# A change to a kernel

A Trainium2 kernel in Tile for eight cores. Each change is traced through the code before it is run; then its result is given, and at the end why.

## The inputs

From the reference program:

~~~python
kernel_name = 'mk_seq_postln_d1_jaxref_r4_1d5d1b'
~~~

The reference program's inputs, by name, type and shape, before any split over the cores:

~~~text
L0_attn_hidden_states: bfloat16 [4, 512, 512]
L0_attn_Wq: bfloat16 [512, 1024]
L0_attn_Wk: bfloat16 [512, 1024]
L0_attn_Wv: bfloat16 [512, 2048]
L0_attn_Wg: bfloat16 [512, 2048]
L0_attn_Ws: bfloat16 [512, 1024]
L0_attn_Wo: bfloat16 [2048, 512]
L0_attn_g_norm_weight: bfloat16 [128]
L0_ffn_U: bfloat16 [8, 512, 64]
L0_ffn_V: bfloat16 [8, 64, 512]
L0_ffn_W1: bfloat16 [512, 512]
L0_ffn_b1: bfloat16 [512]
L0_ffn_W2: bfloat16 [512, 8]
L0_ffn_b2: bfloat16 [8]
~~~

## The kernel

This version passes the check below.

~~~python
import functools
from concourse import bass, mybir
from concourse.kernels.custom_comms.operand import DstId, remote_transfer
from concourse.libnrt import (
    TRN2_NUM_CORES_PER_NODE,
    PhysicalAddress,
    get_dma_mask_from_physical,
    logical_to_physical_core_id,
)
from concourse.masks import make_identity
NODE = TRN2_NUM_CORES_PER_NODE
BF = mybir.dt.bfloat16
F32 = mybir.dt.float32
AF = mybir.ActivationFunctionType
ALU = mybir.AluOpType
AX = mybir.AxisListType
EMAX = 78962960182680.69
EMIN = 1.2664165549094176e-14
def input_shard_spec():
    return {"L0_attn_hidden_states": (("core_a", "core_b"), "hbm", None)}
@functools.cache
def pair_plan(node_id_4):
    phys_of = [
        logical_to_physical_core_id(lg, node_id_4, trn_type="TRN2") for lg in range(NODE)
    ]
    out = {}
    for lg, ps in enumerate(phys_of):
        pd = phys_of[lg ^ 1]
        out[ps] = (lg % 8, pd, get_dma_mask_from_physical(ps, pd))
    return tuple(out[p] for p in range(NODE))
@functools.cache
def root_plan(node_id_4):
    phys_of = [
        logical_to_physical_core_id(lg, node_id_4, trn_type="TRN2") for lg in range(NODE)
    ]
    out = {}
    for base in range(0, NODE, 8):
        root = phys_of[base]
        masks = [get_dma_mask_from_physical(phys_of[base + r], root) for r in range(8)]
        total = sum(bin(m).count("1") for m in masks[1:])
        for r in range(8):
            out[phys_of[base + r]] = (r, root, masks[r], total)
    return tuple(out[p] for p in range(NODE))
def kernel(tc, ins, outs):
    nc = tc.nc
    w = {k.replace("L0_attn_", "").replace("L0_ffn_", ""): v for k, v in ins.items()}
    out = outs[0]
    with (
        tc.sbuf_pool(name="sb", bufs=1) as sb,
        tc.sbuf_pool(name="wk", bufs=2) as wk,
        tc.psum_pool(name="ps", bufs=8) as pp,
    ):
        def P32(shape=(128, 512)):
            t = pp.tile(list(shape), F32, name="bank", tag="bank")
            return t
        def PBF():
            return pp.tile([128, 1024], BF, name="bankb", tag="bank")
        loads = []
        def load(o, i):
            ins_ = nc.sync.dma_start(out=o, in_=i)
            loads.append(ins_.ins)
            if len(loads) > 8:
                tc.add_manual_dep(
                    ins_.ins, loads[-4].name,
                    mybir.DependencyInfo(mybir.DependencyClass.Sync, mybir.DependencyReason.DATA), reason="load pacing")
        x = sb.tile([128, 2, 512], BF, name="x")
        xin = w["hidden_states"].rearrange("o t d -> (o t) d")
        for b in range(2):
            load(x[:, b, :], xin[b * 128 : (b + 1) * 128, :])
        def load_w(name, ncols, piece, first=False, tag=None, lo=0):
            t = sb.tile([128, 4, ncols], BF, name="w" + name, tag=tag or "w" + name)
            src = w[name].rearrange("(c p) n -> p c n", p=128)[:, :, lo : lo + ncols]
            for j in range(0, ncols, piece):
                if first and j == 0:
                    for c in range(4):
                        load(t[:, c, 0:piece], src[:, c, 0:piece])
                else:
                    load(t[:, :, j : j + piece], src[:, :, j : j + piece])
            return t
        ws = load_w("Ws", 1024, 512, first=True)
        wkk = load_w("Wk", 1024, 512)
        wq = load_w("Wq", 1024, 512)
        wv = load_w("Wv", 2048, 512)
        wgs = [load_w("Wg", 1024, 512, tag="wWs"), load_w("Wg", 1024, 512, tag="wWk", lo=1024)]
        vu = sb.tile([128, 2, 4, 512], BF, name="vu", tag="wWq")
        vin = vu[:, 0]
        uin = vu[:, 1].rearrange("p c (k r) -> p c k r", k=8)
        load(vin, w["V"].rearrange("(c k) r d -> (k r) c d", c=4))
        for c in range(4):
            load(uin[:, c], w["U"].rearrange("k (c p) r -> p c k r", p=128)[:, c])
        wo = sb.tile([128, 16, 512], BF, name="wo", tag="wWv")
        wos = w["Wo"].rearrange("(h p) n -> p h n", p=128)
        for j in range(0, 16, 4):
            load(wo[:, j : j + 4, :], wos[:, j : j + 4, :])
        w1 = load_w("W1", 512, 512)
        gn = sb.tile([128, 1], BF, name="gn")
        load(gn[:], w["g_norm_weight"].rearrange("(p o) -> p o", o=1))
        w2 = sb.tile([128, 4, 8], BF, name="w2")
        load(w2[:], w["W2"].rearrange("(c p) k -> p c k", p=128))
        b1 = sb.tile([128, 4], BF, name="b1")
        load(b1[:], w["b1"].rearrange("(c p) -> p c", p=128))
        b2 = sb.tile([128, 8], BF, name="b2")
        load(b2[:], w["b2"].rearrange("(o k) -> o k", o=1).to_broadcast([128, 8]))
        ident = sb.tile([128, 128], BF, name="ident")
        make_identity(nc, ident[:])
        ones = sb.tile([128, 128], BF, name="ones")
        nc.gpsimd.memset(ones[:], 1.0)
        tri = sb.tile([128, 128], BF, name="tri")
        nc.gpsimd.affine_select(
            tri[:], ones[:], pattern=[[1, 128]], compare_op=ALU.is_ge, fill=0.0, base=0, channel_multiplier=-1
        )
        half = sb.tile([128, 16], F32, name="half")
        nc.gpsimd.memset(half[:], -0.5)
        zeros = sb.tile([128, 1024], BF, name="zeros")
        nc.gpsimd.memset(zeros[:], 0.0)
        flip = [0]
        def evac(o, i, eng=None):
            if eng is None:
                eng = "v" if flip[0] % 2 == 0 else "s"
                flip[0] += 1
            if eng == "v":
                nc.vector.tensor_copy(o, i)
            else:
                nc.scalar.copy(o, i)
        mm = nc.tensor.matmul
        V, A_, G = nc.vector, nc.scalar, nc.gpsimd
        tri4 = tri[:, None, :].to_broadcast([128, 4, 128])
        def ts(b):
            return slice(b * 128, b * 128 + 128)
        xT = sb.tile([128, 4, 256], BF, name="xT")
        E = sb.tile([128, 2, 1024], BF, name="E")
        k = sb.tile([128, 2, 1024], BF, name="k")
        ET = sb.tile([128, 2, 8, 128], BF, name="ET")
        kT = sb.tile([128, 2, 8, 128], BF, name="kT")
        qT = sb.tile([128, 8, 256], BF, name="qT")
        v = sb.tile([128, 2, 2048], BF, name="v")
        sg = sb.tile([128, 2, 2048], BF, name="sg")
        Sa = sb.tile([128, 520], BF, name="Sa")
        Sva = sb.tile([128, 1024], BF, name="Sva")
        St = sb.tile([128, 520], BF, name="St")
        Svt = sb.tile([128, 1024], BF, name="Svt")
        R = sb.tile([128, 520], BF, name="R")
        Rv = sb.tile([128, 1024], BF, name="Rv")
        Tm = sb.tile([128, 512], BF, name="Tm")
        Dz = sb.tile([128, 8, 128], BF, name="Dz")
        rZ = sb.tile([128, 2, 1024], F32, name="rZ")
        Tvm = sb.tile([128, 1024], BF, name="Tvm")
        P = sb.tile([128, 2, 1024], BF, name="P")
        esum = sb.tile([128, 2, 16], F32, name="esum")
        us = sb.tile([128, 2, 16], F32, name="us")
        PT = sb.tile([128, 2, 8, 128], BF, name="PT")
        oT = sb.tile([128, 2, 16, 128], BF, name="oT")
        gnf = sb.tile([128, 1], F32, name="gnf")
        VT = sb.tile([128, 4, 512], BF, name="VT")
        UT = sb.tile([128, 4, 512], BF, name="UT")
        oa = sb.tile([128, 2, 512], BF, name="oa")
        every = [sb.tile([128, 8, 512], BF, name=f"every{b}") for b in range(2)]
        AT, WT, on, num, okt, et, mxt = {}, {}, {}, {}, {}, {}, {}
        def warm_up():
            ps = P32()
            for _ in range(28):
                mm(ps[:, 0:128], lhsT=ones[:], rhs=ones[:], start=True, stop=True)
        def x_t(b):
            pt = PBF()
            for c in range(4):
                nc.tensor.transpose(pt[:, c * 128 : (c + 1) * 128], x[:, b, c * 128 : (c + 1) * 128], ident[:])
            evac(xT[:, :, ts(b)], pt[:, 0:512].rearrange("p (c t) -> p c t", c=4), "v")
        def proj(wt, col, blocks):
            ps = [P32() for _ in blocks]
            for c in range(4):
                for i, b in enumerate(blocks):
                    mm(ps[i][:], lhsT=xT[:, c, ts(b)], rhs=wt[:, c, col : col + 512], start=(c == 0), stop=(c == 3))
            return ps
        def s_proj(hf):
            sl = slice(hf * 512, (hf + 1) * 512)
            for b, ps in enumerate(proj(ws, hf * 512, (0, 1))):
                raw = wk.tile([128, 512], BF, name="raw")
                A_.activation(raw[:], ps[:], AF.Exp)
                V.tensor_scalar(E[:, b, sl], raw[:], EMAX, EMIN, op0=ALU.min, op1=ALU.max)
        def k_proj(hf):
            for b, ps in enumerate(proj(wkk, hf * 512, (0, 1))):
                evac(k[:, b, hf * 512 : (hf + 1) * 512], ps[:], "s")
        def state_k():
            for b in range(2):
                ps = P32()
                for h in range(16):
                    p, r = divmod(h, 2)
                    mm(ps[r * 64 : r * 64 + 64, p * 64 : p * 64 + 64], lhsT=k[:, b, h * 64 : h * 64 + 64], rhs=E[:, b, h * 64 : h * 64 + 64], start=True, stop=True)
                if b == 0:
                    evac(Sa[:, 0:512], ps[:], "s")
                else:
                    V.tensor_tensor(St[:, 0:512], ps[:], Sa[:, 0:512], op=ALU.add)
            for b in range(2):
                ps = P32()
                for p in range(8):
                    mm(ps[:, p : p + 1], lhsT=E[:, b, p * 128 : p * 128 + 128], rhs=ones[:, 0:1], start=True, stop=True)
                if b == 0:
                    evac(Sa[:, 512:520], ps[:, 0:8], "s")
                else:
                    V.tensor_tensor(St[:, 512:520], ps[:, 0:8], Sa[:, 512:520], op=ALU.add)
        def transposes(src, dst, b):
            pt = PBF()
            for p in range(8):
                nc.tensor.transpose(pt[:, p * 128 : (p + 1) * 128], src[:, b, p * 128 : (p + 1) * 128], ident[:])
            evac(dst[:, b].rearrange("p a t -> p (a t)"), pt[:], "v")
        def q_proj(i, eng):
            ps = P32()
            for j in range(2):
                p = i * 2 + j
                for c in range(4):
                    mm(ps[:, j * 256 : j * 256 + 256], lhsT=wq[:, c, p * 128 : p * 128 + 128], rhs=xT[:, c, :], start=(c == 0), stop=(c == 3))
            evac(qT[:, i * 2 : i * 2 + 2, :].rearrange("p a t -> p (a t)"), ps[:], eng)
        def scores(dst, L, Rr, mode):
            for g in range(2):
                ps = [P32(), P32()]
                for j in range(4):
                    p = g * 4 + j
                    for r in range(2):
                        mm(ps[r][:, j * 128 : j * 128 + 128], lhsT=L(p)[r * 64 : r * 64 + 64], rhs=Rr(p)[r * 64 : r * 64 + 64], start=True, stop=True)
                for r in range(2):
                    o4 = dst[:].rearrange("p (a r) t -> p a r t", r=2)[:, g * 4 : g * 4 + 4, r, :]
                    if mode[r] == "v":
                        V.tensor_tensor(o4, ps[r][:].rearrange("p (a t) -> p a t", a=4), tri4, op=ALU.mult)
                    else:
                        rw = wk.tile([128, 4, 128], BF, name="rw")
                        A_.copy(rw[:].rearrange("p a t -> p (a t)"), ps[r][:])
                        G.affine_select(
                            o4, rw[:], pattern=[[0, 4], [1, 128]], compare_op=ALU.is_ge, fill=0.0, base=0, channel_multiplier=-1)
        def a_scores(b, mode):
            AT[b] = wk.tile([128, 16, 128], BF, name="sc", bufs=3)
            scores(AT[b], lambda p: kT[:, b, p, :], lambda p: qT[:, p, ts(b)], mode)
        def w_scores(b):
            WT[b] = wk.tile([128, 16, 128], BF, name="sc", bufs=3)
            scores(WT[b], lambda p: ET[:, b, p, :], lambda p: PT[:, b, p, :], "vs")
        def recv_k():
            for eng, c0 in ((V, 0), (G, 4)):
                eng.tensor_tensor(
                    Dz[:, c0 : c0 + 4, :], ident[:, None, :].to_broadcast([128, 4, 128]),
                    R[:, 512 + c0 : 516 + c0].rearrange("p (a o) -> p a o", o=1).to_broadcast([128, 4, 128]), op=ALU.mult)
            V.tensor_tensor(Tm[:], R[:, 0:512], Sa[:, 0:512], op=ALU.add)
        def recv_v():
            V.tensor_tensor(Tvm[:], Rv[:], Sva[:], op=ALU.add)
        def z_sums(b):
            Dz2 = Dz[:].rearrange("p a t -> p (a t)")
            for hf in range(2):
                sl = slice(hf * 512, hf * 512 + 512)
                ps = P32()
                mm(ps[:], lhsT=tri[:], rhs=E[:, b, sl], start=True, stop=False)
                if b == 1:
                    mm(ps[:], lhsT=ones[:], rhs=E[:, 0, sl], start=False, stop=False)
                mm(ps[:], lhsT=ones[:], rhs=Dz2[:, sl], start=False, stop=True)
                A_.activation(rZ[:, b, sl], ps[:], AF.Ln)
        def z_inv(b):
            A_.activation(rZ[:, b, :], rZ[:, b, :], AF.Exp, scale=-1.0)
        def numer(b):
            Sx = R if b == 0 else Tm
            nps = [P32(), P32()]
            for p in range(8):
                for r in range(2):
                    mm(nps[r][:, p * 64 : p * 64 + 64], lhsT=qT[r * 64 : r * 64 + 64, p, ts(b)], rhs=Sx[r * 64 : r * 64 + 64, p * 64 : p * 64 + 64], start=(p == 0), stop=False)
            for r in range(2):
                for p in range(8):
                    mm(nps[r][:, p * 64 : p * 64 + 64], lhsT=AT[b][:, 2 * p + r, :], rhs=E[:, b, (2 * p + r) * 64 : (2 * p + r) * 64 + 64], start=False, stop=(p == 7))
            num[b] = nps
            okt[b] = wk.tile([128, 8, 2, 64], F32, name="ok", bufs=1)
            et[b] = wk.tile([128, 8, 2, 64], BF, name="e", bufs=2)
            mxt[b] = wk.tile([128, 2, 8], F32, name="mx", bufs=2)
        def softmax(b, r):
            rz4 = rZ[:, b].rearrange("p (a r m) -> p a r m", r=2, m=64)
            P4 = P[:, b].rearrange("p (a r m) -> p a r m", r=2, m=64)
            ok, e, mx = okt[b], et[b], mxt[b]
            V.tensor_tensor(ok[:, :, r, :], num[b][r][:].rearrange("p (a m) -> p a m", m=64), rz4[:, :, r, :], op=ALU.mult)
            V.tensor_reduce(mx[:, r], ok[:, :, r, :], axis=AX.X, op=ALU.max)
            df = wk.tile([128, 8, 64], BF, name="df", bufs=2)
            V.tensor_tensor(df[:], ok[:, :, r, :], mx[:, r].rearrange("p (h o) -> p h o", o=1).to_broadcast([128, 8, 64]), op=ALU.subtract)
            A_.activation(e[:, :, r, :], df[:], AF.Exp, scale=0.125)
            G.tensor_tensor(P4[:, :, r, :], e[:, :, r, :], rz4[:, :, r, :], op=ALU.mult)
        def p_sum(b):
            V.tensor_reduce(esum[:, b], et[b][:].rearrange("p a r m -> p (a r) m"), axis=AX.X, op=ALU.add)
            V.scalar_tensor_tensor(us[:, b], esum[:, b], 128e-5, esum[:, b], op0=ALU.mult, op1=ALU.mult)
        def v_proj(qt, engs):
            for b, ps in enumerate(proj(wv, qt * 512, (0, 1))):
                evac(v[:, b, qt * 512 : (qt + 1) * 512], ps[:], engs[b])
        def state_v():
            for b in range(2):
                for hf in range(2):
                    ps = P32()
                    for h in range(hf * 8, hf * 8 + 8):
                        p, r = divmod(h - hf * 8, 2)
                        mm(ps[r * 64 : r * 64 + 64, p * 128 : p * 128 + 128], lhsT=E[:, b, h * 64 : h * 64 + 64], rhs=v[:, b, h * 128 : h * 128 + 128], start=True, stop=True)
                    sl = slice(hf * 512, 512 + hf * 512)
                    if b == 0:
                        evac(Sva[:, sl], ps[:], "s")
                    else:
                        V.tensor_tensor(Svt[:, sl], ps[:], Sva[:, sl], op=ALU.add)
        def gate(b, qt):
            (ps,) = proj(wgs[qt // 2], qt % 2 * 512, (b,))
            A_.activation(sg[:, b, qt * 512 : (qt + 1) * 512], ps[:], AF.Silu)
        def readout(b, g):
            if g == 0:
                on[b] = wk.tile([128, 16, 128], BF, name="on", bufs=2)
            Sx = Rv if b == 0 else Tvm
            ops = [P32(), P32()]
            for j in range(4):
                p = g * 4 + j
                for r in range(2):
                    mm(ops[r][:, j * 128 : j * 128 + 128], lhsT=PT[r * 64 : r * 64 + 64, b, p, :], rhs=Sx[r * 64 : r * 64 + 64, p * 128 : p * 128 + 128], start=(j == 0), stop=False)
            for r in range(2):
                for j in range(4):
                    h = (g * 4 + j) * 2 + r
                    mm(ops[r][:, j * 128 : j * 128 + 128], lhsT=WT[b][:, h, :], rhs=v[:, b, h * 128 : h * 128 + 128], start=False, stop=(j == 3))
            ss = wk.tile([128, 8], F32, name="ss")
            for r in range(2):
                for j in range(4):
                    sq = wk.tile([128, 128], BF, name="sq")
                    A_.activation(sq[:], ops[r][:, j * 128 : j * 128 + 128], AF.Square, accum_out=ss[:, 2 * j + r : 2 * j + r + 1])
            sp = wk.tile([128, 8], F32, name="sp")
            G.tensor_tensor(sp[:], ss[:], us[:, b, g * 8 : g * 8 + 8], op=ALU.add)
            rs = wk.tile([128, 8], F32, name="rs")
            G.tensor_tensor(rs[:], sp[:], half[:, 0:8], op=ALU.pow)
            for r in range(2):
                for j in range(4):
                    h = (g * 4 + j) * 2 + r
                    V.scalar_tensor_tensor(
                        on[b][:, h, :], ops[r][:, j * 128 : j * 128 + 128], rs[:, 2 * j + r : 2 * j + r + 1],
                        sg[:, b, h * 128 : h * 128 + 128], op0=ALU.mult, op1=ALU.mult)
        def o_t(b, g):
            pt = PBF()
            for j in range(8):
                nc.tensor.transpose(pt[:, j * 128 : (j + 1) * 128], on[b][:, g * 8 + j, :], ident[:])
            V.tensor_scalar(oT[:, b, g * 8 : g * 8 + 8, :].rearrange("p a t -> p (a t)"), pt[:], gnf[:], None, op0=ALU.mult)
        def layernorm(src, dst):
            st = wk.tile([128, 6], F32, name="st")
            mv = wk.tile([128, 2], F32, name="mv")
            V.bn_stats(st[:], src)
            V.bn_aggr(mv[:], st[:])
            ve = wk.tile([128, 1], F32, name="ve")
            G.tensor_scalar(ve[:], mv[:, 1:2], 1e-5, None, op0=ALU.add)
            rs = wk.tile([128, 1], F32, name="lrs")
            G.tensor_tensor(rs[:], ve[:], half[:, 0:1], op=ALU.pow)
            V.tensor_scalar(dst, src, mv[:, 0:1], rs[:], op0=ALU.subtract, op1=ALU.mult)
        def prep_uv(i):
            src, dst = ((vin, VT), (vu[:, 1], UT))[i // 2]
            g = i % 2
            pt = PBF()
            for j in range(2):
                for c in range(4):
                    nc.tensor.transpose(
                        pt[:, (j * 4 + c) * 128 : (j * 4 + c + 1) * 128],
                        src[:, c, (g * 2 + j) * 128 : (g * 2 + j + 1) * 128], ident[:])
            evac(dst[:, g * 2 : g * 2 + 2, :].rearrange("p a n -> p (a n)"), pt[:], "s")
        def out_proj(b):
            ps = P32()
            mm(ps[:], lhsT=ident[:], rhs=x[:, b, :], start=True, stop=False)
            for h in range(16):
                mm(ps[:], lhsT=oT[:, b, h, :], rhs=wo[:, h, :], start=False, stop=(h == 15))
            x1 = wk.tile([128, 512], BF, name="x1", bufs=2)
            layernorm(ps[:], x1[:])
            return x1
        def ffn_1(x1):
            pt = PBF()
            for c in range(4):
                nc.tensor.transpose(pt[:, c * 128 : (c + 1) * 128], x1[:, c * 128 : (c + 1) * 128], ident[:])
            x1T = wk.tile([128, 4, 128], BF, name="x1T", bufs=2)
            evac(x1T[:].rearrange("p c t -> p (c t)"), pt[:, 0:512], "v")
            hT = wk.tile([128, 4, 128], BF, name="hT", bufs=2)
            for i in range(2):
                hp = P32()
                for e in (2 * i, 2 * i + 1):
                    for c in range(4):
                        mm(hp[:, e % 2 * 128 : e % 2 * 128 + 128], lhsT=w1[:, c, e * 128 : e * 128 + 128], rhs=x1T[:, c, :], start=(c == 0), stop=(c == 3))
                for e in (2 * i, 2 * i + 1):
                    A_.activation(hT[:, e, :], hp[:, e % 2 * 128 : e % 2 * 128 + 128], AF.Relu, bias=b1[:, e : e + 1])
            vx = P32()
            for i in range(4):
                for c in range(4):
                    mm(vx[:, i * 128 : i * 128 + 128], lhsT=VT[:, c, i * 128 : i * 128 + 128], rhs=x1T[:, c, :], start=(c == 0), stop=(c == 3))
            lp = P32()
            mm(lp[:, 0:8], lhsT=ones[0:1, :], rhs=b2[0:1, :], start=True, stop=False)
            for e in range(4):
                mm(lp[:, 0:8], lhsT=hT[:, e, :], rhs=w2[:, e, :], start=False, stop=(e == 3))
            nmx = wk.tile([128, 1], F32, name="nmx")
            V.tensor_reduce(nmx[:], lp[:, 0:8], axis=AX.X, op=ALU.max, negate=True)
            ea = wk.tile([128, 8], F32, name="ea")
            es = wk.tile([128, 1], F32, name="es")
            A_.activation(ea[:], lp[:, 0:8], AF.Exp, bias=nmx[:], accum_out=es[:])
            vxs = wk.tile([128, 512], BF, name="vxs", bufs=2)
            evac(vxs[:], vx[:], "s")
            return vxs, ea, es
        def ffn_2(b, x1, vxs, ea, es):
            ri = wk.tile([128, 1], F32, name="ri")
            V.reciprocal(ri[:], es[:])
            al = wk.tile([128, 8], BF, name="al")
            V.tensor_scalar(al[:], ea[:], ri[:], None, op0=ALU.mult)
            fo = P32()
            mm(fo[:], lhsT=ident[:], rhs=x1[:], start=True, stop=False)
            ax = P32()
            for kk in range(8):
                c, o = divmod(kk, 2)
                mm(ax[o * 64 : o * 64 + 64, c * 128 : c * 128 + 128], lhsT=al[:, kk : kk + 1].to_broadcast([128, 64]), rhs=ident[:], start=True, stop=True)
            vT = wk.tile([128, 512], BF, name="vT", bufs=2)
            V.tensor_tensor(vT[:], ax[:], vxs[:], op=ALU.mult)
            for c in range(4):
                mm(fo[:], lhsT=vT[:, c * 128 : c * 128 + 128], rhs=UT[:, c, :], start=False, stop=(c == 3))
            layernorm(fo[:], oa[:, b, :])
        with (
            tc.collective(
                replica_groups=[list(range(8))], shared_outs=[R[:], Rv[:], every[0][:], every[1][:]], sems=4
            ) as cc,
            tc.manual_schedule(engines={
                mybir.EngineType.PE, mybir.EngineType.Activation, mybir.EngineType.DVE, mybir.EngineType.Pool}),
        ):
            same = pair_plan(0) == pair_plan(1) and root_plan(0) == root_plan(1)
            NARMS = NODE if same else 4 * NODE
            def to_partner(src, dst, sem, ns):
                for arm in tc.SwitchCoreId([mybir.EngineType.Pool], n=NARMS):
                    rank, pd, mask = pair_plan(arm.node_id_4 & 1)[arm.pa.phys]
                    pa = PhysicalAddress.from_phys(pd)
                    cc.remote_dma_fused([remote_transfer(
                        dst_ids=[DstId(rid=pa.rid, pnc=pa.pnc)], dma_engine_mask=mask, remote_sem=sem.sem,
                        src=src if rank % 2 == 0 else zeros[:, 0 : src.shape[1]], dst=dst)])
                    n = bin(mask).count("1")
                cc.wait_inc(sem, n, acquire=[dst], expected_ns=ns)
            def gather(b):
                ov = out.rearrange("b t d -> (b t) d").rearrange("(r c p) d -> c p r d", r=8, c=2)[b]
                sem = cc.sems[2 + b]
                for arm in tc.SwitchCoreId([mybir.EngineType.Pool, mybir.EngineType.SP], n=NARMS):
                    rank, root, mask, total = root_plan(arm.node_id_4 & 1)[arm.pa.phys]
                    if rank == 0:
                        nc.sync.dma_start(out=ov[:, 0, :], in_=oa[:, b, :])
                        cc.wait_inc(sem, total, acquire=[every[b][:]])
                        nc.sync.dma_start(out=ov[:, 1:8, :], in_=every[b][:, 1:8, :])
                    else:
                        pa = PhysicalAddress.from_phys(root)
                        cc.remote_dma_fused([remote_transfer(
                            dst_ids=[DstId(rid=pa.rid, pnc=pa.pnc)], dma_engine_mask=mask, remote_sem=sem.sem,
                            src=oa[:, b, :], dst=every[b][:, rank, :])])
            warm_up()
            x_t(0)
            x_t(1)
            s_proj(0)
            s_proj(1)
            k_proj(0)
            k_proj(1)
            state_k()
            to_partner(St[:], R[:], cc.sems[0], 5000)
            for b in range(2):
                transposes(k, kT, b)
            q_proj(0, "s")
            q_proj(1, "s")
            for b in range(2):
                transposes(E, ET, b)
            recv_k()
            z_sums(0)
            z_sums(1)
            z_inv(0)
            z_inv(1)
            q_proj(2, "v")
            q_proj(3, "v")
            a_scores(0, "vv")
            v_proj(0, "ss")
            numer(0)
            a_scores(1, "ss")
            softmax(0, 0)
            v_proj(1, "ss")
            numer(1)
            softmax(0, 1)
            v_proj(2, "ss")
            softmax(1, 0)
            v_proj(3, "ss")
            transposes(P, PT, 0)
            state_v()
            to_partner(Svt[:], Rv[:], cc.sems[1], 5000)
            softmax(1, 1)
            w_scores(0)
            gate(0, 0)
            p_sum(0)
            gate(0, 1)
            transposes(P, PT, 1)
            gate(0, 2)
            w_scores(1)
            gate(0, 3)
            p_sum(1)
            recv_v()
            V.tensor_scalar(gnf[:], gn[:], 128.0 ** 0.5, None, op0=ALU.mult)
            readout(0, 0)
            gate(1, 0)
            gate(1, 1)
            readout(0, 1)
            gate(1, 2)
            gate(1, 3)
            readout(1, 0)
            o_t(0, 0)
            prep_uv(0)
            prep_uv(1)
            o_t(0, 1)
            readout(1, 1)
            xa = out_proj(0)
            prep_uv(2)
            prep_uv(3)
            o_t(1, 0)
            o_t(1, 1)
            xb = out_proj(1)
            fa = ffn_1(xa)
            fb = ffn_1(xb)
            ffn_2(0, xa, *fa)
            gather(0)
            ffn_2(1, xb, *fb)
            gather(1)
~~~

## The check

Each version is built for the chip and then run in the instruction-level simulator with its race detector on. The run must end, and the outputs must be finite and agree with the reference within bounds. A version can fail by a data race, a semaphore race, a deadlock, NaN or inf, wrong values, a read of memory that it has not written, or a refusal by the build. The simulator fills memory that was never written with NaN and refuses most reads of bytes that still belong to an earlier tile. Tile gives a tile its slot at its first write; tiles of one tag take their slots in the order in which the code first writes them, while other ready work may be reordered; a deadlock over slots is found when the kernel is built.

## Change 1, to the kernel above

~~~diff
--- before.py
+++ after.py
@@ -198,11 +198,11 @@
                     evac(Sa[:, 512:520], ps[:, 0:8], "s")
                 else:
                     V.tensor_tensor(St[:, 512:520], ps[:, 0:8], Sa[:, 512:520], op=ALU.add)
-        def transposes(src, dst, b):
+        def transposes(src, dst, b, eng):
             pt = PBF()
             for p in range(8):
                 nc.tensor.transpose(pt[:, p * 128 : (p + 1) * 128], src[:, b, p * 128 : (p + 1) * 128], ident[:])
-            evac(dst[:, b].rearrange("p a t -> p (a t)"), pt[:], "v")
+            evac(dst[:, b].rearrange("p a t -> p (a t)"), pt[:], eng)
         def q_proj(i, eng):
             ps = P32()
             for j in range(2):
@@ -210,28 +210,29 @@
                 for c in range(4):
                     mm(ps[:, j * 256 : j * 256 + 256], lhsT=wq[:, c, p * 128 : p * 128 + 128], rhs=xT[:, c, :], start=(c == 0), stop=(c == 3))
             evac(qT[:, i * 2 : i * 2 + 2, :].rearrange("p a t -> p (a t)"), ps[:], eng)
-        def scores(dst, L, Rr, mode):
-            for g in range(2):
-                ps = [P32(), P32()]
-                for j in range(4):
-                    p = g * 4 + j
-                    for r in range(2):
-                        mm(ps[r][:, j * 128 : j * 128 + 128], lhsT=L(p)[r * 64 : r * 64 + 64], rhs=Rr(p)[r * 64 : r * 64 + 64], start=True, stop=True)
+        def scores(dst, L, Rr, g, mode):
+            ps = [P32(), P32()]
+            for j in range(4):
+                p = g * 4 + j
                 for r in range(2):
-                    o4 = dst[:].rearrange("p (a r) t -> p a r t", r=2)[:, g * 4 : g * 4 + 4, r, :]
-                    if mode[r] == "v":
-                        V.tensor_tensor(o4, ps[r][:].rearrange("p (a t) -> p a t", a=4), tri4, op=ALU.mult)
-                    else:
-                        rw = wk.tile([128, 4, 128], BF, name="rw")
-                        A_.copy(rw[:].rearrange("p a t -> p (a t)"), ps[r][:])
-                        G.affine_select(
-                            o4, rw[:], pattern=[[0, 4], [1, 128]], compare_op=ALU.is_ge, fill=0.0, base=0, channel_multiplier=-1)
-        def a_scores(b, mode):
-            AT[b] = wk.tile([128, 16, 128], BF, name="sc", bufs=3)
-            scores(AT[b], lambda p: kT[:, b, p, :], lambda p: qT[:, p, ts(b)], mode)
-        def w_scores(b):
-            WT[b] = wk.tile([128, 16, 128], BF, name="sc", bufs=3)
-            scores(WT[b], lambda p: ET[:, b, p, :], lambda p: PT[:, b, p, :], "vs")
+                    mm(ps[r][:, j * 128 : j * 128 + 128], lhsT=L(p)[r * 64 : r * 64 + 64], rhs=Rr(p)[r * 64 : r * 64 + 64], start=True, stop=True)
+            for r in range(2):
+                o4 = dst[:].rearrange("p (a r) t -> p a r t", r=2)[:, g * 4 : g * 4 + 4, r, :]
+                if mode[r] == "v":
+                    V.tensor_tensor(o4, ps[r][:].rearrange("p (a t) -> p a t", a=4), tri4, op=ALU.mult)
+                else:
+                    rw = wk.tile([128, 4, 128], BF, name="rw")
+                    A_.copy(rw[:].rearrange("p a t -> p (a t)"), ps[r][:])
+                    G.affine_select(
+                        o4, rw[:], pattern=[[0, 4], [1, 128]], compare_op=ALU.is_ge, fill=0.0, base=0, channel_multiplier=-1)
+        def a_scores(b, g, mode):
+            if g == 0:
+                AT[b] = wk.tile([128, 16, 128], BF, name="sc", bufs=3)
+            scores(AT[b], lambda p: kT[:, b, p, :], lambda p: qT[:, p, ts(b)], g, mode)
+        def w_scores(b, g, mode):
+            if g == 0:
+                WT[b] = wk.tile([128, 16, 128], BF, name="sc", bufs=3)
+            scores(WT[b], lambda p: ET[:, b, p, :], lambda p: PT[:, b, p, :], g, mode)
         def recv_k():
             for eng, c0 in ((V, 0), (G, 4)):
                 eng.tensor_tensor(
@@ -309,20 +310,19 @@
                 for j in range(4):
                     h = (g * 4 + j) * 2 + r
                     mm(ops[r][:, j * 128 : j * 128 + 128], lhsT=WT[b][:, h, :], rhs=v[:, b, h * 128 : h * 128 + 128], start=False, stop=(j == 3))
-            ss = wk.tile([128, 8], F32, name="ss")
             for r in range(2):
+                ss = wk.tile([128, 4], F32, name="ss")
                 for j in range(4):
                     sq = wk.tile([128, 128], BF, name="sq")
-                    A_.activation(sq[:], ops[r][:, j * 128 : j * 128 + 128], AF.Square, accum_out=ss[:, 2 * j + r : 2 * j + r + 1])
-            sp = wk.tile([128, 8], F32, name="sp")
-            G.tensor_tensor(sp[:], ss[:], us[:, b, g * 8 : g * 8 + 8], op=ALU.add)
-            rs = wk.tile([128, 8], F32, name="rs")
-            G.tensor_tensor(rs[:], sp[:], half[:, 0:8], op=ALU.pow)
-            for r in range(2):
+                    A_.activation(sq[:], ops[r][:, j * 128 : j * 128 + 128], AF.Square, accum_out=ss[:, j : j + 1])
+                sp = wk.tile([128, 4], F32, name="sp")
+                G.tensor_tensor(sp[:], ss[:], us[:, b].rearrange("p (a r) -> p a r", r=2)[:, g * 4 : g * 4 + 4, r], op=ALU.add)
+                rs = wk.tile([128, 4], F32, name="rs")
+                G.tensor_tensor(rs[:], sp[:], half[:, 0:4], op=ALU.pow)
                 for j in range(4):
                     h = (g * 4 + j) * 2 + r
                     V.scalar_tensor_tensor(
-                        on[b][:, h, :], ops[r][:, j * 128 : j * 128 + 128], rs[:, 2 * j + r : 2 * j + r + 1],
+                        on[b][:, h, :], ops[r][:, j * 128 : j * 128 + 128], rs[:, j : j + 1],
                         sg[:, b, h * 128 : h * 128 + 128], op0=ALU.mult, op1=ALU.mult)
         def o_t(b, g):
             pt = PBF()
@@ -349,60 +349,67 @@
                         pt[:, (j * 4 + c) * 128 : (j * 4 + c + 1) * 128],
                         src[:, c, (g * 2 + j) * 128 : (g * 2 + j + 1) * 128], ident[:])
             evac(dst[:, g * 2 : g * 2 + 2, :].rearrange("p a n -> p (a n)"), pt[:], "s")
-        def out_proj(b):
-            ps = P32()
-            mm(ps[:], lhsT=ident[:], rhs=x[:, b, :], start=True, stop=False)
-            for h in range(16):
-                mm(ps[:], lhsT=oT[:, b, h, :], rhs=wo[:, h, :], start=False, stop=(h == 15))
-            x1 = wk.tile([128, 512], BF, name="x1", bufs=2)
-            layernorm(ps[:], x1[:])
-            return x1
-        def ffn_1(x1):
+        po, x1, x1T, hT, vxs, ea, es, al, vT, fo = {}, {}, {}, {}, {}, {}, {}, {}, {}, {}
+        def out_proj(b, g):
+            if g == 0:
+                po[b] = P32()
+                mm(po[b][:], lhsT=ident[:], rhs=x[:, b, :], start=True, stop=False)
+            for h in range(g * 8, g * 8 + 8):
+                mm(po[b][:], lhsT=oT[:, b, h, :], rhs=wo[:, h, :], start=False, stop=(h == 15))
+        def norm_1(b):
+            x1[b] = wk.tile([128, 512], BF, name="x1", bufs=2)
+            layernorm(po[b][:], x1[b][:])
+        def x1_t(b):
             pt = PBF()
             for c in range(4):
-                nc.tensor.transpose(pt[:, c * 128 : (c + 1) * 128], x1[:, c * 128 : (c + 1) * 128], ident[:])
-            x1T = wk.tile([128, 4, 128], BF, name="x1T", bufs=2)
-            evac(x1T[:].rearrange("p c t -> p (c t)"), pt[:, 0:512], "v")
-            hT = wk.tile([128, 4, 128], BF, name="hT", bufs=2)
+                nc.tensor.transpose(pt[:, c * 128 : (c + 1) * 128], x1[b][:, c * 128 : (c + 1) * 128], ident[:])
+            x1T[b] = wk.tile([128, 4, 128], BF, name="x1T", bufs=2)
+            evac(x1T[b][:].rearrange("p c t -> p (c t)"), pt[:, 0:512], "v")
+        def ffn_h(b):
+            hT[b] = wk.tile([128, 4, 128], BF, name="hT", bufs=2)
             for i in range(2):
                 hp = P32()
                 for e in (2 * i, 2 * i + 1):
                     for c in range(4):
-                        mm(hp[:, e % 2 * 128 : e % 2 * 128 + 128], lhsT=w1[:, c, e * 128 : e * 128 + 128], rhs=x1T[:, c, :], start=(c == 0), stop=(c == 3))
+                        mm(hp[:, e % 2 * 128 : e % 2 * 128 + 128], lhsT=w1[:, c, e * 128 : e * 128 + 128], rhs=x1T[b][:, c, :], start=(c == 0), stop=(c == 3))
                 for e in (2 * i, 2 * i + 1):
-                    A_.activation(hT[:, e, :], hp[:, e % 2 * 128 : e % 2 * 128 + 128], AF.Relu, bias=b1[:, e : e + 1])
+                    A_.activation(hT[b][:, e, :], hp[:, e % 2 * 128 : e % 2 * 128 + 128], AF.Relu, bias=b1[:, e : e + 1])
+        def ffn_v(b):
             vx = P32()
             for i in range(4):
                 for c in range(4):
-                    mm(vx[:, i * 128 : i * 128 + 128], lhsT=VT[:, c, i * 128 : i * 128 + 128], rhs=x1T[:, c, :], start=(c == 0), stop=(c == 3))
+                    mm(vx[:, i * 128 : i * 128 + 128], lhsT=VT[:, c, i * 128 : i * 128 + 128], rhs=x1T[b][:, c, :], start=(c == 0), stop=(c == 3))
+            vxs[b] = wk.tile([128, 512], BF, name="vxs", bufs=2)
+            evac(vxs[b][:], vx[:], "s")
+        def router(b):
             lp = P32()
             mm(lp[:, 0:8], lhsT=ones[0:1, :], rhs=b2[0:1, :], start=True, stop=False)
             for e in range(4):
-                mm(lp[:, 0:8], lhsT=hT[:, e, :], rhs=w2[:, e, :], start=False, stop=(e == 3))
+                mm(lp[:, 0:8], lhsT=hT[b][:, e, :], rhs=w2[:, e, :], start=False, stop=(e == 3))
             nmx = wk.tile([128, 1], F32, name="nmx")
             V.tensor_reduce(nmx[:], lp[:, 0:8], axis=AX.X, op=ALU.max, negate=True)
-            ea = wk.tile([128, 8], F32, name="ea")
-            es = wk.tile([128, 1], F32, name="es")
-            A_.activation(ea[:], lp[:, 0:8], AF.Exp, bias=nmx[:], accum_out=es[:])
-            vxs = wk.tile([128, 512], BF, name="vxs", bufs=2)
-            evac(vxs[:], vx[:], "s")
-            return vxs, ea, es
-        def ffn_2(b, x1, vxs, ea, es):
+            ea[b] = wk.tile([128, 8], F32, name="ea")
+            es[b] = wk.tile([128, 1], F32, name="es")
+            A_.activation(ea[b][:], lp[:, 0:8], AF.Exp, bias=nmx[:], accum_out=es[b][:])
+        def alpha(b):
             ri = wk.tile([128, 1], F32, name="ri")
-            V.reciprocal(ri[:], es[:])
-            al = wk.tile([128, 8], BF, name="al")
-            V.tensor_scalar(al[:], ea[:], ri[:], None, op0=ALU.mult)
-            fo = P32()
-            mm(fo[:], lhsT=ident[:], rhs=x1[:], start=True, stop=False)
+            V.reciprocal(ri[:], es[b][:])
+            al[b] = wk.tile([128, 8], BF, name="al")
+            V.tensor_scalar(al[b][:], ea[b][:], ri[:], None, op0=ALU.mult)
+        def mix(b):
             ax = P32()
             for kk in range(8):
                 c, o = divmod(kk, 2)
-                mm(ax[o * 64 : o * 64 + 64, c * 128 : c * 128 + 128], lhsT=al[:, kk : kk + 1].to_broadcast([128, 64]), rhs=ident[:], start=True, stop=True)
-            vT = wk.tile([128, 512], BF, name="vT", bufs=2)
-            V.tensor_tensor(vT[:], ax[:], vxs[:], op=ALU.mult)
+                mm(ax[o * 64 : o * 64 + 64, c * 128 : c * 128 + 128], lhsT=al[b][:, kk : kk + 1].to_broadcast([128, 64]), rhs=ident[:], start=True, stop=True)
+            vT[b] = wk.tile([128, 512], BF, name="vT", bufs=2)
+            V.tensor_tensor(vT[b][:], ax[:], vxs[b][:], op=ALU.mult)
+        def ffn_u(b):
+            fo[b] = P32()
+            mm(fo[b][:], lhsT=ident[:], rhs=x1[b][:], start=True, stop=False)
             for c in range(4):
-                mm(fo[:], lhsT=vT[:, c * 128 : c * 128 + 128], rhs=UT[:, c, :], start=False, stop=(c == 3))
-            layernorm(fo[:], oa[:, b, :])
+                mm(fo[b][:], lhsT=vT[b][:, c * 128 : c * 128 + 128], rhs=UT[:, c, :], start=False, stop=(c == 3))
+        def norm_2(b):
+            layernorm(fo[b][:], oa[:, b, :])
         with (
             tc.collective(
                 replica_groups=[list(range(8))], shared_outs=[R[:], Rv[:], every[0][:], every[1][:]], sems=4
@@ -444,12 +451,13 @@
             k_proj(1)
             state_k()
             to_partner(St[:], R[:], cc.sems[0], 5000)
-            for b in range(2):
-                transposes(k, kT, b)
+            V.tensor_scalar(gnf[:], gn[:], 128.0 ** 0.5, None, op0=ALU.mult)
+            transposes(k, kT, 0, "v")
+            transposes(k, kT, 1, "v")
             q_proj(0, "s")
             q_proj(1, "s")
-            for b in range(2):
-                transposes(E, ET, b)
+            a_scores(0, 0, "vv")
+            a_scores(1, 0, "vv")
             recv_k()
             z_sums(0)
             z_sums(1)
@@ -457,53 +465,72 @@
             z_inv(1)
             q_proj(2, "v")
             q_proj(3, "v")
-            a_scores(0, "vv")
+            a_scores(0, 1, "vv")
+            a_scores(1, 1, "vs")
+            numer(0)
             v_proj(0, "ss")
-            numer(0)
-            a_scores(1, "ss")
             softmax(0, 0)
-            v_proj(1, "ss")
             numer(1)
             softmax(0, 1)
+            transposes(E, ET, 0, "s")
+            v_proj(1, "ss")
+            softmax(1, 0)
+            transposes(P, PT, 0, "v")
             v_proj(2, "ss")
-            softmax(1, 0)
+            softmax(1, 1)
+            w_scores(0, 0, "vs")
+            w_scores(0, 1, "vs")
+            transposes(E, ET, 1, "s")
             v_proj(3, "ss")
-            transposes(P, PT, 0)
+            transposes(P, PT, 1, "v")
             state_v()
             to_partner(Svt[:], Rv[:], cc.sems[1], 5000)
-            softmax(1, 1)
-            w_scores(0)
+            p_sum(0)
             gate(0, 0)
-            p_sum(0)
             gate(0, 1)
-            transposes(P, PT, 1)
+            w_scores(1, 0, "vs")
+            w_scores(1, 1, "vs")
+            readout(0, 0)
             gate(0, 2)
-            w_scores(1)
             gate(0, 3)
             p_sum(1)
+            readout(0, 1)
             recv_v()
-            V.tensor_scalar(gnf[:], gn[:], 128.0 ** 0.5, None, op0=ALU.mult)
-            readout(0, 0)
             gate(1, 0)
             gate(1, 1)
-            readout(0, 1)
+            readout(1, 0)
             gate(1, 2)
             gate(1, 3)
-            readout(1, 0)
             o_t(0, 0)
+            readout(1, 1)
             prep_uv(0)
+            o_t(0, 1)
+            out_proj(0, 0)
+            out_proj(0, 1)
+            norm_1(0)
             prep_uv(1)
-            o_t(0, 1)
-            readout(1, 1)
-            xa = out_proj(0)
             prep_uv(2)
+            o_t(1, 0)
             prep_uv(3)
-            o_t(1, 0)
+            out_proj(1, 0)
             o_t(1, 1)
-            xb = out_proj(1)
-            fa = ffn_1(xa)
-            fb = ffn_1(xb)
-            ffn_2(0, xa, *fa)
+            x1_t(0)
+            out_proj(1, 1)
+            ffn_h(0)
+            ffn_v(0)
+            norm_1(1)
+            router(0)
+            x1_t(1)
+            alpha(0)
+            ffn_h(1)
+            mix(0)
+            router(1)
+            ffn_v(1)
+            alpha(1)
+            ffn_u(0)
+            mix(1)
+            norm_2(0)
             gather(0)
-            ffn_2(1, xb, *fb)
+            ffn_u(1)
+            norm_2(1)
             gather(1)
~~~

### Trace

1. Hunks in order.
   - `transposes` gains `eng` for its evacuation.
   - `scores`, `a_scores`, `w_scores` handle one half `g` per call. The "sc" tile (bufs=3) is made at `g == 0`.
   - `readout` makes `ss`, `sp`, `rs` as [128, 4] tiles per `r`, and reads `us` through a strided view.
   - `out_proj`, `ffn_1`, `ffn_2` are split into `out_proj(b, g)`, `norm_1`, `x1_t`, `ffn_h`, `ffn_v`, `router`, `alpha`, `mix`, `ffn_u`, `norm_2`, with state in dicts.
   - The call list is reordered. The `gnf` line moves from after `recv_v()` to just after the first `to_partner`. `E` transposes move later, and first halves of the scores move ahead of `recv_k()`.

2. `transposes(..., eng)`: all six calls pass four arguments: k twice "v", E twice "s", P twice "v". ScalarE and VectorE both read PSUM and write SBUF. Legal.

3. Scores. `a_scores(0, 0)` and `a_scores(1, 0)` use p = 0..3. `q_proj(0)` and `q_proj(1)` fill `qT` 0..3, and both `kT` blocks are transposed before. `a_scores(b, 1)` uses p = 4..7, after `q_proj(2)` and `q_proj(3)`. `numer(0)` and `numer(1)` both follow their second halves. "sc" order is AT0, AT1, WT0, WT1. WT1 reuses AT0's slot, whose last reader is `numer(0)`, issued long before `w_scores(1, 0)`. This closes.

4. `readout`. Head h = (g*4+j)*2+r. The view `us[:, b].rearrange("p (a r) -> p a r", r=2)[:, g*4:g*4+4, r]` yields index 2(g*4+j)+r. For g=1, r=1, j=3 that is 15, and h = 15. `ss[:, j:j+1]` gets all four columns before the sum. `rs[:, j:j+1]` is an fp32 [P, 1] scalar. Pool reads SBUF only. Indices agree.

5. Producers before readers in the later part. `p_sum(0)` precedes `readout(0, 0)`, and `p_sum(1)` precedes `readout(1, 0)`. `recv_v()` precedes `readout(1, 0)`, the first user of `Tvm`. `transposes(E, ET, 0)` and `transposes(P, PT, 0)` precede `w_scores(0, 0)`; block 1 likewise. `gate(0, 0)` and `gate(0, 1)` fill `sg` heads 0..7 for `readout(0, 0)`, and gates 2 and 3 the rest. All four `prep_uv` calls precede `ffn_v(0)` and `ffn_u(0)`.

6. Banks. The largest held set around softmax is two banks each for `numer(0)` and `numer(1)`, plus E's transpose and two of `v_proj`: seven of eight, and `v_proj` is evacuated by ScalarE. At the tail `po[1]` is held over `x1_t(0)`, leaving room. No bank is retained in a way that blocks its own reader.

7. The moved `gnf` line: `V.tensor_scalar(gnf[:], gn[:], 128.0 ** 0.5, None, op0=ALU.mult)`. Who writes `gn`, and when can that load run? Its load is `load(gn[:], ...)`, traced after `wo` (four loads: j = 0, 4, 8, 12) and `w1` (one load). `load` appends itself and then adds a Sync dependency on `loads[-4].name`. For gn: loads[-1] is gn, [-2] is w1, [-3] is wo j=12, [-4] is wo j=8. So gn cannot be loaded until the third piece of `wo` has been.

8. When can `wo` be written? It is made with `tag="wWv"`, and `load_w("Wv", 2048, 512)` has tag "wWv" as well, in pool `sb` with bufs=1. There is one slot, so the first write of `wo` needs `wv` released, which needs the matmuls of `v_proj(0)` to `v_proj(3)` done. Likewise `vu` takes "wWq", so it needs `q_proj(3)`; it stands ahead of `wo` on the pacing chain. In the old order `gnf` stood after `v_proj(3)`, so every link pointed backwards.

9. Could VectorE step past `gnf` while it waits? `tc.manual_schedule(engines={... PE, ... Activation, ... DVE, ... Pool})` names DVE and PE, so those engines keep the written order. The Trainium skill states that VectorE's queue is strict FIFO. SP is not in the set, but reordering on SP does not help: the pacing edge of step 7 is explicit.

10. The cycle by hand. DVE finishes `state_k`, then reaches `gnf` and waits for gn. Behind it stand the evacuations of `transposes(k, kT, 0, "v")` and `(k, kT, 1, "v")`. PE performs both transposes and `q_proj(0)`, `q_proj(1)` (ScalarE evacuates), then stands at `a_scores(0, 0)`, which reads `kT` as `lhsT`. `kT` is unwritten because DVE is stuck. PE therefore never reaches `q_proj(2)`, `q_proj(3)`, or any `v_proj`. "wWq" and "wWv" stay taken, so `vu` and `wo` never load, and gn never loads. The cycle is gnf → gn → wo j=8 → slot wWv → v_proj → a_scores → kT → DVE behind gnf. It holds on every schedule that respects the manual order, on all eight cores.

11. Might the partner exchange alter that? `to_partner` runs on Pool and feeds only `R`; it unblocks neither gn nor kT. The matmuls before it are complete. Nothing there opens the loop.

12. Remaining places. `alpha`, `mix` and `norm_2` take two-slot tags used by b = 0 and 1 once each, so no third use arises. `ffn_u(0)` precedes `norm_2(0)`, which precedes `gather(0)`; the order for b = 1 is the same. No wait on `cc.sems` is altered. These close.

13. Weighing: the arithmetic, slots of "sc" and bank use hold up. The hoisted `gnf` line waits on a load paced behind `wo`, whose slot is freed only by work queued behind that same line. The forecast is a deadlock, a slot cycle that the build should find. The remaining doubt is how strictly `manual_schedule` holds the order on DVE.

Verdict before the run: it deadlocks (chance of passing: 7 in 100).

### Result

The version deadlocked.

~~~text
concourse.bass_interp.DeadlockException: Deadlock detected!
Tile vu_129 (needed by I-130, InstDMACopy from kernel.py::60) is waiting for a slot of tag 'wWq' of pool 'sb' (bufs=1); all of that tag's slots are held by wWq_115.
If the tiles on a line above must be live at the same time, raise bufs= for their tag or give some of them another tag.
Core 0, ins I-133, InstDMACopy from kernel.py::60 deadlocked waiting for instruction I-130, InstDMACopy from kernel.py::60 to complete in instruction I-133
Core 0, ins I-134, InstDMACopy from kernel.py::60 deadlocked waiting for instruction I-131, InstDMACopy from kernel.py::60 to complete in instruction I-134
Core 0, ins I-147, InstDMACopy from kernel.py::60 deadlocked waiting for instruction I-141, InstDMACopy from kernels/ti
~~~

## Trying a fix

Step 10 of the trace found this cycle. In the message, vu_129 waits for wWq_115, which q_proj(2) and q_proj(3) must still read; I-133 and I-134 are loads waiting for I-130 and I-131, three loads back, as the pacing in load orders. The gnf line must follow v_proj(3) again.

~~~diff
--- before.py
+++ after.py
@@ -452,5 +452,4 @@
             state_k()
             to_partner(St[:], R[:], cc.sems[0], 5000)
-            V.tensor_scalar(gnf[:], gn[:], 128.0 ** 0.5, None, op0=ALU.mult)
             transposes(k, kT, 0, "v")
             transposes(k, kT, 1, "v")
@@ -497,4 +496,5 @@
             readout(0, 1)
             recv_v()
+            V.tensor_scalar(gnf[:], gn[:], 128.0 ** 0.5, None, op0=ALU.mult)
             gate(1, 0)
             gate(1, 1)
~~~

After recv_v() every link of gn's load points back: q_proj(3) frees wWq and v_proj(3) frees wWv before VectorE reaches gnf, and o_t(0, 0), its first reader, still follows. No tile or bank is added. The numer pairs hold four of eight banks, and AT0's slot is free before WT1. The residual risk is a fault in the rest of the reordering that the deadlock hid; the hand check of producers and slots found none. Chance of passing: 91 in 100.

The patched version passed the check.

The run confirms that the build orders every instruction once `gnf` follows `recv_v()`, and that no second fault shows in the simulator; the patched version was not run on a chip. The patch cures the fault for the check. It gives up only the hoist of this one line. The try's "must follow v_proj(3) again" is stricter than needed: with the load order kept, `gnf` need only stand behind the VectorE work that PE waits for up to the matmuls of `v_proj(3)`. Issuing `load(gn[:], ...)` ahead of the `wgs`, `vu` and `wo` loads might have kept the hoist, but no run tested that.

## Why change 1 failed

The deciding rule comes from the code: VectorE, kept in written order by `tc.manual_schedule`, must not wait for a load whose pacing chain passes through a one-slot tag that is freed only by work needing a VectorE instruction behind the wait. Before the change, `gnf` stood behind all of `q_proj` and `v_proj`, the last readers of `wq` and `wv`, and this protected it. The build stops here.

On a chip. The build stops while the instructions are being ordered, so no program exists and nothing reaches a chip.

The trace in hindsight. Steps 7 to 10 decided it: pacing back to `wo` and `vu`, one-slot tags, and VectorE held in order. Step 10 traced the loop through "wWv"; the message names "wWq", which that step also listed as held.

Step 12 is false in "used by b = 0 and 1 once each, so no third use arises": `norm_1` and `norm_2` both call `layernorm`, so its tags `st`, `mv`, `ve` and `lrs` are each taken four times. The patched version does that too, and passed.

The result settles the doubt left in the last step about how strictly the order on DVE is held.

To carry over. When an instruction is hoisted in a fixed engine order, trace its operand's load back through pacing edges and shared one-slot tags. Check that no slot on that path is freed only by work that is queued behind the hoisted line or needs, on any engine, something queued behind it.
